# A change to a kernel

A Trainium2 kernel in Tile. Each change is traced through the code before it is run; then its result is given, and at the end why.

## The kernel

This version passes the check below.

~~~python
from contextlib import ExitStack
import concourse.bass as bass
import concourse.tile as tile
from concourse import mybir
from concourse._compat import with_exitstack
from concourse.masks import make_identity
FP = mybir.dt.float32
BF = mybir.dt.bfloat16
I32 = mybir.dt.int32
U16 = mybir.dt.uint16
AF = mybir.ActivationFunctionType
ALU = mybir.AluOpType
AX = mybir.AxisListType
PSUM = bass.MemoryType.PSUM
DVE = mybir.EngineType.DVE
P = 128
BIG = 1.0e30
def row_broadcast(ap, n):
    return bass.AP(tensor=ap.tensor, offset=ap.offset, ap=[[0, P], [1, n]])
@with_exitstack
def graph_block(
    ctx: ExitStack,
    tc: tile.TileContext,
    x: bass.AP,
    src: bass.AP,
    dst: bass.AP,
    gnn_W1: bass.AP,
    gnn_b1: bass.AP,
    gnn_W2: bass.AP,
    att_src: bass.AP,
    att_dst: bass.AP,
    gnn_b2: bass.AP,
    w_qkv: bass.AP,
    w_out: bass.AP,
    b_out: bass.AP,
    Wg: bass.AP,
    bg: bass.AP,
    f_W1: bass.AP,
    f_b1: bass.AP,
    f_W2: bass.AP,
    f_b2: bass.AP,
    out: bass.AP,
):
    nc = tc.nc
    N, D = x.shape
    E = src.shape[0]
    NX, _, H = f_W1.shape
    HEADS, DH = 8, 64
    INNER = HEADS * DH
    EPS = 1e-5
    NB = (N + P - 1) // P
    FULL = N // P
    LAST = N - FULL * P
    EP = 125
    EC = E // EP
    assert EP * EC == E and D == 2 * P and INNER == 4 * P and H == 4 * P
    G = 8
    NT = -(-((E + NB * (P - 1)) // P) // G) * G
    NGRP = NT // G
    NS = 8
    HT = NT // 2
    assert HT <= 512 and NB <= P
    def rows(i):
        return P if i < FULL else LAST
    const = ctx.enter_context(tc.tile_pool(name="const", bufs=1))
    keep = ctx.enter_context(tc.tile_pool(name="keep", bufs=1))
    dram = ctx.enter_context(tc.tile_pool(name="dram", bufs=1, space=bass.MemoryType.DRAM))
    ident = const.tile([P, P], FP, name="ident")
    make_identity(nc, ident)
    iota_f = const.tile([P, P], FP, name="iota_f")
    nc.gpsimd.iota(iota_f, pattern=[[1, P]], base=0, channel_multiplier=0, allow_small_or_imprecise_dtypes=True)
    iota_v = const.tile([P, P], FP, name="iota_v")
    nc.gpsimd.iota(iota_v, pattern=[[1, P]], base=P, channel_multiplier=0, allow_small_or_imprecise_dtypes=True)
    pcol = const.tile([P, 1], FP, name="pcol")
    nc.gpsimd.iota(pcol, pattern=[[0, 1]], base=0, channel_multiplier=1, allow_small_or_imprecise_dtypes=True)
    ones = const.tile([P, P], FP, name="ones")
    nc.vector.memset(ones, 1.0)
    eps_t = const.tile([P, 1], FP, name="eps_t")
    nc.vector.memset(eps_t, EPS)
    b1_bc = const.tile([P, D], FP, name="b1_bc")
    nc.scalar.dma_start(b1_bc, row_broadcast(gnn_b1, D))
    b2_bc = const.tile([P, D], FP, name="b2_bc")
    nc.scalar.dma_start(b2_bc, row_broadcast(gnn_b2, D))
    xres = keep.tile([P, NB, D], FP, name="xres")
    RW = D + 2
    dinv = keep.tile([P, NB], FP, name="dinv")
    srcidx = keep.tile([P, NT], I32, name="srcidx")
    dlx = keep.tile([P, NT], FP, name="dlx")
    pen = keep.tile([P, NT], FP, name="pen")
    blk_i = keep.tile([1, NT], I32, name="blk_i")
    OHT = keep.tile([NB, NT], FP, name="OHT")
    w2x = keep.tile([P, 2, D + 2], FP, name="w2x")
    ytab = dram.tile([N, D], FP, name="ytab")
    gtab = dram.tile([N, RW], FP, name="gtab")
    slots = [dram.tile([P * NT, 1], I32, name=f"slots{k}") for k in range(NS)]
    with ExitStack() as s1:
        edge = s1.enter_context(tc.tile_pool(name="edge", bufs=1))
        e2 = s1.enter_context(tc.tile_pool(name="e2", bufs=2))
        dense = s1.enter_context(tc.tile_pool(name="dense", bufs=1))
        d2 = s1.enter_context(tc.tile_pool(name="d2", bufs=2))
        ps1 = s1.enter_context(tc.tile_pool(name="ps1", bufs=1, space=PSUM))
        dst_i = edge.tile([EP, EC], I32, name="dst_i")
        nc.sync.dma_start(dst_i, dst.rearrange("(p c) -> p c", c=EC))
        src_i = edge.tile([EP, EC], I32, name="src_i")
        nc.sync.dma_start(src_i, src.rearrange("(p c) -> p c", c=EC))
        XL = 12
        for i in range(0, FULL, XL):
            nc.sync.dma_start(
                xres[:, i : i + XL, :], x[i * P : (i + XL) * P, :].rearrange("(i p) d -> p i d", p=P)
            )
        nc.sync.dma_start(xres[:LAST, FULL, :], x[FULL * P :, :])
        w1 = dense.tile([P, 2, D], FP, name="w1")
        nc.scalar.dma_start(w1, gnn_W1.rearrange("(k p) d -> p k d", p=P))
        nc.scalar.dma_start(w2x[:, :, 0:D], gnn_W2.rearrange("(k p) d -> p k d", p=P))
        att = dense.tile([P, 2, 2], FP, name="att")
        nc.scalar.dma_start(att[:, :, 0:1], att_src.rearrange("(k p x) -> p k x", p=P, x=1))
        nc.scalar.dma_start(att[:, :, 1:2], att_dst.rearrange("(k p x) -> p k x", p=P, x=1))
        wq = dense.tile([P, 4, D], FP, name="wq")
        nc.scalar.dma_start(wq, w_qkv[0:INNER, :].rearrange("(j p) c -> p j c", p=P))
        wo = dense.tile([P, 2, INNER], FP, name="wo")
        nc.scalar.dma_start(wo, w_out.rearrange("(o p) c -> p o c", p=P))
        bo = dense.tile([1, D], FP, name="bo")
        nc.scalar.dma_start(bo, b_out.rearrange("(x d) -> x d", x=1))
        merged = edge.tile([P, NT], I32, name="merged")
        nc.gpsimd.memset(merged, 0)
        for k in range(NS):
            nc.scalar.dma_start(slots[k].rearrange("(p t) x -> p (t x)", p=P), merged)
        blk_f = edge.tile([EP, EC], FP, name="blk_f")
        dl_i = edge.tile([EP, EC], I32, name="dl_i")
        dl_f = edge.tile([EP, EC], FP, name="dl_f")
        nc.vector.tensor_single_scalar(dl_i, dst_i, P - 1, op=ALU.bitwise_and)
        nc.vector.tensor_copy(dl_f, dl_i)
        nc.vector.tensor_single_scalar(dst_i, dst_i, 7, op=ALU.logical_shift_right)
        nc.vector.tensor_copy(blk_f, dst_i)
        pk = src_i
        nc.vector.tensor_scalar(pk, src_i, 8, P, op0=ALU.logical_shift_left, op1=ALU.bitwise_or)
        nc.vector.tensor_tensor(pk, pk, dl_i, op=ALU.bitwise_or)
        onesE = edge.tile([EP, EC], FP, name="onesE")
        nc.gpsimd.memset(onesE, 1.0)
        pos = edge.tile([EP, EC], FP, name="pos")
        nc.vector.memset(pos, 0.0)
        cnt = edge.tile([EP, NB], FP, name="cnt")
        for b in range(NB):
            oh = e2.tile([EP, EC], BF, name="oh")
            nc.vector.tensor_scalar(oh, blk_f, float(b), None, op0=ALU.is_equal)
            run = e2.tile([EP, EC], FP, name="run")
            nc.vector.tensor_tensor_scan(run, onesE, oh, 0.0, op0=ALU.mult, op1=ALU.add)
            nc.vector.copy_predicated(pos, oh.bitcast(U16), run)
            nc.scalar.copy(cnt[:, b : b + 1], run[:, EC - 1 : EC])
        upper = edge.tile([EP, EP], FP, name="upper")
        nc.vector.tensor_scalar(upper, iota_f[:EP, :EP], pcol[:EP], None, op0=ALU.is_gt)
        before = ps1.tile([EP, NB], FP, name="small")
        nc.tensor.matmul(before, upper, cnt, start=True, stop=True)
        base = edge.tile([EP, NB], FP, name="base")
        nc.vector.tensor_copy(base, before)
        total = ps1.tile([P, NB], FP, name="small")
        nc.tensor.matmul(total, ones[:EP, :], cnt, start=True, stop=True)
        nt_i = edge.tile([P, NB], I32, name="nt_i")
        nc.vector.tensor_scalar(nt_i, total, float(P - 1), None, op0=ALU.add)
        nc.vector.tensor_single_scalar(nt_i, nt_i, 7, op=ALU.logical_shift_right)
        bounds = edge.tile([P, 2, NB], FP, name="bounds")
        nt_f = edge.tile([P, NB], FP, name="nt_f")
        nc.vector.tensor_copy(nt_f, nt_i)
        nc.vector.tensor_tensor_scan(bounds[:, 1, :], ones[:, :NB], nt_f, 0.0, op0=ALU.mult, op1=ALU.add)
        nc.vector.tensor_sub(bounds[:, 0, :], bounds[:, 1, :], nt_f)
        nc.vector.scalar_tensor_tensor(
            base, bounds[:EP, 0, :], float(P), base, op0=ALU.mult, op1=ALU.add
        )
        nc.vector.tensor_scalar(base, base, -1.0, None, op0=ALU.add)
        for b in range(NB):
            oh = e2.tile([EP, EC], BF, name="oh")
            nc.vector.tensor_scalar(oh, blk_f, float(b), None, op0=ALU.is_equal)
            nc.vector.scalar_tensor_tensor(pos, oh, base[:, b : b + 1], pos, op0=ALU.mult, op1=ALU.add)
        pos_i = dst_i
        addr = edge.tile([EP, EC], I32, name="addr")
        nc.vector.tensor_copy(pos_i, pos)
        nc.vector.tensor_single_scalar(dl_i, pos_i, P - 1, op=ALU.bitwise_and)
        nc.vector.tensor_single_scalar(pos_i, pos_i, 7, op=ALU.logical_shift_right)
        nc.vector.scalar_tensor_tensor(addr, dl_i, float(NT), pos_i, op0=ALU.mult, op1=ALU.add)
        for c in range(EC):
            nc.gpsimd.indirect_dma_start(
                out=slots[c % NS][:, :],
                out_offset=bass.IndirectOffsetOnAxis(ap=addr[:, c : c + 1], axis=0),
                in_=pk[:, c : c + 1],
                in_offset=None,
            )
        nc.vector.memset(bounds[:, 1, NB - 1 : NB], 1.0e9)
        bcol = edge.tile([NB, 2], FP, name="bcol")
        for j in range(2):
            pt = ps1.tile([P, P], FP, name="small")
            nc.tensor.transpose(pt[:NB, :], bounds[:, j, :], ident)
            nc.vector.tensor_copy(bcol[:, j : j + 1], pt[:NB, 0:1])
        blk_t = edge.tile([P, NT], FP, name="blk_t")
        iota_t = blk_t[:NB, :]
        nc.gpsimd.iota(iota_t, pattern=[[1, NT]], base=0, channel_multiplier=0, allow_small_or_imprecise_dtypes=True)
        nc.vector.tensor_scalar(OHT, iota_t, bcol[:, 0:1], None, op0=ALU.is_ge)
        nc.vector.scalar_tensor_tensor(OHT, iota_t, bcol[:, 1:2], OHT, op0=ALU.is_lt, op1=ALU.mult)
        bval = edge.tile([NB, P], FP, name="bval")
        nc.vector.tensor_scalar(bval, ones[:NB, :], pcol[:NB], None, op0=ALU.mult)
        for h in range(2):
            pb = ps1.tile([P, HT], FP, name="small")
            nc.tensor.matmul(pb, bval, OHT[:, h * HT : (h + 1) * HT], start=True, stop=True)
            nc.vector.tensor_copy(blk_t[:, h * HT : (h + 1) * HT], pb)
        nc.vector.tensor_copy(blk_i, blk_t[0:1, :])
        nc.vector.memset(pen[:, 0:1], -BIG)
        nc.vector.tensor_tensor(pen[:, 1:], blk_t[:, 1:], blk_t[:, : NT - 1], op=ALU.not_equal)
        nc.vector.tensor_scalar(pen[:, 1:], pen[:, 1:], -BIG, None, op0=ALU.mult)
        iota_b = edge.tile([P, P], BF, name="iota_b")
        nc.vector.tensor_copy(iota_b, iota_f)
        deg = ps1.tile([P, NB], FP, name="deg")
        KD = 8
        for c0 in range(0, EC, KD):
            ohd = e2.tile([EP, KD, P], BF, name="ohd")
            ohb = e2.tile([EP, KD, NB], BF, name="ohb")
            nc.vector.tensor_tensor(
                ohb, iota_f[:EP, None, :NB].to_broadcast([EP, KD, NB]),
                blk_f[:, c0 : c0 + KD, None].to_broadcast([EP, KD, NB]), op=ALU.is_equal,
            )
            for k in range(KD):
                c = c0 + k
                nc.vector.tensor_scalar(ohd[:, k, :], iota_b[:EP], dl_f[:, c : c + 1], None, op0=ALU.is_equal)
                nc.tensor.matmul(deg, ohd[:, k, :], ohb[:, k, :], start=(c == 0), stop=(c == EC - 1))
        sdeg = edge.tile([P, NB], FP, name="sdeg")
        nc.scalar.activation(sdeg, deg, AF.Sqrt, bias=ones[:, 0:1], scale=1.0)
        nc.vector.reciprocal(dinv, sdeg)
        mv = dense.tile([P, NB, 2], FP, name="mv")
        nc.vector.memset(mv[:, NB - 1, :], 1.0)
        rstd = dense.tile([P, NB], FP, name="rstd")
        for i in range(NB):
            n = rows(i)
            st = d2.tile([P, 6], FP, name="st")
            nc.vector.bn_stats(st[:n], xres[:n, i, :])
            nc.vector.bn_aggr(mv[:n, i, :], st[:n])
        nc.scalar.activation(rstd, mv[:, :, 1], AF.Sqrt, bias=eps_t, scale=1.0)
        nc.vector.reciprocal(rstd, rstd)
        wkvT = dense.tile([P, 2, 2 * INNER], FP, name="wkvT")
        for j in range(8):
            wr = d2.tile([P, D], FP, name="wr")
            nc.scalar.dma_start(wr, w_qkv[INNER + j * P : INNER + (j + 1) * P, :])
            pt = ps1.tile([P, 2, P], FP, name="tp", bufs=2)
            for k in range(2):
                nc.tensor.transpose(pt[:, k, :], wr[:, k * P : (k + 1) * P], ident)
            nc.scalar.copy(wkvT[:, :, j * P : (j + 1) * P], pt)
        wmean = dense.tile([P, 2, 2 * HEADS], FP, name="wmean")
        for k in range(2):
            wk3 = wkvT[:, k, :].rearrange("p (h d) -> p h d", d=DH)
            nc.vector.tensor_reduce(wmean[:, k, :], wk3, AX.X, ALU.add)
            nc.vector.tensor_scalar(wmean[:, k, :], wmean[:, k, :], 1.0 / DH, None, op0=ALU.mult)
            nc.vector.tensor_tensor(
                wk3, wk3, wmean[:, k, :, None].to_broadcast([P, 2 * HEADS, DH]), op=ALU.subtract
            )
        woT = dense.tile([P, 4, D], FP, name="woT")
        for j in range(4):
            pt = ps1.tile([P, 2, P], FP, name="tp", bufs=2)
            for o in range(2):
                nc.tensor.transpose(pt[:, o, :], wo[:, o, j * P : (j + 1) * P], ident)
            nc.scalar.copy(woT[:, j, :], pt.rearrange("p o c -> p (o c)"))
        w2T = dense.tile([P, 2, D], FP, name="w2T")
        for o in range(2):
            pt = ps1.tile([P, 2, P], FP, name="tp", bufs=2)
            for k in range(2):
                nc.tensor.transpose(pt[:, k, :], w2x[:, k, o * P : (o + 1) * P], ident)
            nc.scalar.copy(w2T[:, o, :], pt.rearrange("p k c -> p (k c)"))
        for k in range(2):
            pa = ps1.tile([P, 2], FP, name="small")
            for o in range(2):
                nc.tensor.matmul(pa, w2T[:, o, k * P : (k + 1) * P], att[:, o, :], start=(o == 0), stop=(o == 1))
            nc.scalar.copy(w2x[:, k, D : D + 2], pa)
        def normed_T(i):
            n = rows(i)
            xn = d2.tile([P, D], FP, name="xn")
            nc.vector.tensor_scalar(
                xn[:n], xres[:n, i, :], mv[:n, i, 0:1], rstd[:n, i : i + 1], op0=ALU.subtract, op1=ALU.mult
            )
            pt = ps1.tile([P, 2, P], FP, name="tp", bufs=2)
            for k in range(2):
                nc.tensor.transpose(pt[:, k, :n], xn[:n, k * P : (k + 1) * P], ident[:n, :n])
            xnT = d2.tile([P, 2, P], FP, name="xnT")
            nc.scalar.copy(xnT[:, :, :n], pt[:, :, :n])
            return xnT
        dots = ps1.tile([P, 4, P], FP, name="dots")
        for i in range(NB):
            n = rows(i)
            xnT = normed_T(i)
            pw = ps1.tile([P, D], FP, name="xw")
            for k in range(2):
                nc.tensor.matmul(pw[:n], xnT[:, k, :n], w1[:, k, :], start=(k == 0), stop=(k == 1))
            y = d2.tile([P, D], FP, name="y")
            nc.vector.tensor_scalar(y[:n], pw[:n], dinv[:n, i : i + 1], None, op0=ALU.mult)
            nc.sync.dma_start(ytab[i * P : i * P + n, :], y[:n])
            kv = ps1.tile([P, 2, INNER], FP, name="kv")
            for k in range(2):
                for s in range(2):
                    nc.tensor.matmul(
                        kv[:n, s, :], xnT[:, k, :n], wkvT[:, k, s * INNER : (s + 1) * INNER],
                        start=(k == 0), stop=(k == 1),
                    )
            sq = d2.tile([P, 2, INNER], FP, name="sq")
            nc.scalar.activation(sq[:n], kv[:n], AF.Square)
            var = d2.tile([P, 2, HEADS], FP, name="var")
            nc.vector.tensor_reduce(
                var[:n].rearrange("p s h -> p (s h)"),
                sq[:n].rearrange("p s (h d) -> p (s h) d", d=DH), AX.X, ALU.add,
            )
            nc.vector.tensor_scalar(var[:n], var[:n], 1.0 / DH, EPS, op0=ALU.mult, op1=ALU.add)
            rr = d2.tile([P, HEADS], FP, name="rr")
            nc.vector.tensor_tensor(rr[:n], var[:n, 0, :], var[:n, 1, :], op=ALU.mult)
            nc.scalar.activation(rr[:n], rr[:n], AF.Sqrt)
            nc.vector.reciprocal(rr[:n], rr[:n])
            kk = d2.tile([P, INNER], FP, name="kk")
            nc.scalar.copy(kk[:n], kv[:n, 0, :])
            vv = d2.tile([P, INNER], FP, name="vv")
            nc.vector.tensor_tensor(
                vv[:n].rearrange("p (h d) -> p h d", d=DH),
                kv[:n, 1, :].rearrange("p (h d) -> p h d", d=DH),
                rr[:n, :, None].to_broadcast([n, HEADS, DH]), op=ALU.mult,
            )
            for j in range(4):
                nc.tensor.matmul(
                    dots[:, j, :], vv[:n, j * P : (j + 1) * P], kk[:n, j * P : (j + 1) * P],
                    start=(i == 0 and j == 0), stop=(i == NB - 1), skip_group_check=True,
                )
        dT = dense.tile([P, 4, P], FP, name="dT")
        nc.gpsimd.memset(dT, 0.0)
        for s in range(2):
            h = slice(s * DH, (s + 1) * DH)
            nc.vector.tensor_scalar(dT[h, :, h], dots[h, :, h], 1.0 / N, None, op0=ALU.mult)
        bp = dense.tile([P, 4, D], FP, name="bp")
        for j in range(4):
            pw = ps1.tile([P, D], FP, name="xw")
            nc.tensor.matmul(pw, dT[:, j, :], woT[:, j, :], start=True, stop=True)
            nc.scalar.copy(bp[:, j, :], pw)
        wm = dense.tile([P, 2, D], FP, name="wm")
        for k in range(2):
            pw = ps1.tile([P, D], FP, name="xw")
            for j in range(4):
                nc.tensor.matmul(pw, wq[:, j, k * P : (k + 1) * P], bp[:, j, :], start=(j == 0), stop=(j == 3))
            nc.scalar.copy(wm[:, k, :], pw)
        for i in range(NB):
            n = rows(i)
            xnT = normed_T(i)
            pw = ps1.tile([P, D], FP, name="xw")
            for k in range(2):
                nc.tensor.matmul(pw[:n], xnT[:, k, :n], wm[:, k, :], start=(k == 0), stop=False)
            nc.tensor.matmul(pw[:n], ones[0:1, :n], bo, start=False, stop=True)
            nc.vector.tensor_tensor(xres[:n, i, :], pw[:n], xres[:n, i, :], op=ALU.add)
        for k in range(NS):
            part = e2.tile([P, NT], I32, name="part")
            tc.keep_in_program_order(nc.sync.dma_start(part, slots[k].rearrange("(p t) x -> p (t x)", p=P)))
            if k == 0:
                tc.keep_in_program_order(nc.vector.tensor_copy(merged, part))
            else:
                tc.keep_in_program_order(nc.vector.tensor_tensor(merged, merged, part, op=ALU.bitwise_or))
        nc.vector.tensor_single_scalar(srcidx, merged, 8, op=ALU.logical_shift_right)
        nc.vector.tensor_single_scalar(merged, merged, 255, op=ALU.bitwise_and)
        nc.vector.tensor_copy(dlx, merged)
    def block_registers(g):
        _, v = nc.values_load_multi_w_load_instructions(
            blk_i[0:1, g * G : (g + 1) * G], engines=(DVE,), min_val=0, max_val=NB - 1,
            skip_runtime_bounds_check_because="each tile's block is a sum over a one-hot of NB blocks",
        )
        return v
    small = ctx.enter_context(tc.tile_pool(name="small", bufs=1))
    accp = tc.alloc_tile_pool(name="accp", bufs=1, side="right")
    acc = accp.tile([P, NB, RW], FP, name="acc")
    nc.vector.memset(acc[:, NB - 1, :], 0.0)
    nc.vector.memset(acc[:, :, 0:1], 1.0)
    nc.sync.dma_start(acc[:, :FULL, 1 : D + 1], ytab[: FULL * P, :].rearrange("(i p) d -> p i d", p=P))
    nc.sync.dma_start(acc[:LAST, FULL, 1 : D + 1], ytab[FULL * P :, :])
    with ExitStack() as s2:
        rp = s2.enter_context(tc.tile_pool(name="rp", bufs=3))
        sp = s2.enter_context(tc.tile_pool(name="sp", bufs=2))
        ps2 = s2.enter_context(tc.tile_pool(name="ps2", bufs=1, space=PSUM))
        for g in range(NGRP):
            R = rp.tile([P, G, D], FP, name="R")
            S = sp.tile([P, G, P], FP, name="S")
            blk = block_registers(g)
            for k in range(G):
                t = g * G + k
                nc.gpsimd.indirect_dma_start(
                    out=R[:, k, :], out_offset=None, in_=ytab[:, :],
                    in_offset=bass.IndirectOffsetOnAxis(ap=srcidx[:, t : t + 1], axis=0),
                )
            for k in range(G):
                t = g * G + k
                nc.vector.tensor_scalar(S[:, k, :], iota_v, dlx[:, t : t + 1], None, op0=ALU.is_equal)
                pa = ps2.tile([P, D], FP, name="agg", bufs=4)
                nc.tensor.matmul(pa, S[:, k, :], R[:, k, :], start=True, stop=True)
                a = acc[:, bass.ds(blk[k], 1), 1 : D + 1].rearrange("p x d -> p (x d)")
                nc.vector.tensor_tensor(a, pa, a, op=ALU.add)
        asad = sp.tile([P, 2, NB], FP, name="asad", bufs=1)
        nc.vector.memset(asad, 0.0)
        for i in range(NB):
            n = rows(i)
            h = sp.tile([P, D], FP, name="h")
            nc.vector.scalar_tensor_tensor(
                h, acc[:, i, 1 : D + 1], dinv[:, i : i + 1], b1_bc, op0=ALU.mult, op1=ALU.add
            )
            pt = ps2.tile([P, 2, P], FP, name="tp", bufs=2)
            for k in range(2):
                nc.tensor.transpose(pt[:, k, :], h[:, k * P : (k + 1) * P], ident)
            hT = sp.tile([P, 2, P], FP, name="hT")
            nc.scalar.activation(hT, pt, AF.Relu)
            pw = ps2.tile([P, D + 2], FP, name="pw", bufs=2)
            for k in range(2):
                nc.tensor.matmul(pw[:n], hT[:, k, :n], w2x[:, k, :], start=(k == 0), stop=(k == 1))
            nc.scalar.copy(acc[:n, i, 1:RW], pw[:n, 0 : D + 1])
            nc.vector.tensor_copy(asad[:n, :, i], pw[:n, D : D + 2])
            nc.sync.dma_start(gtab[i * P : i * P + n, :], acc[:n, i, :])
        lift = small.tile([P, 2, NT], FP, name="lift")
        for j in range(2):
            pt = ps2.tile([P, P], FP, name="tp", bufs=2)
            nc.tensor.transpose(pt[:NB, :], asad[:, j, :], ident)
            aT = sp.tile([NB, P], FP, name="aT")
            nc.vector.tensor_copy(aT, pt[:NB, :])
            for h in range(2):
                pl = ps2.tile([P, HT], FP, name="pw", bufs=2)
                nc.tensor.matmul(pl, aT, OHT[:, h * HT : (h + 1) * HT], start=True, stop=True)
                nc.scalar.copy(lift[:, j, h * HT : (h + 1) * HT], pl)
        low = sp.tile([P, 1], FP, name="low")
        nc.vector.tensor_reduce(low, asad[:, 0, :], AX.X, ALU.min)
        pt = ps2.tile([P, P], FP, name="tp", bufs=2)
        nc.tensor.transpose(pt[0:1, :], low, ident)
        low1 = sp.tile([1, 1], FP, name="low1")
        nc.vector.tensor_reduce(low1, pt[0:1, :], AX.X, ALU.min)
        nc.vector.tensor_scalar(low1, low1, -1.0, None, op0=ALU.add)
        pl = ps2.tile([P, 1], FP, name="pw", bufs=2)
        nc.tensor.matmul(pl, ones[0:1, :], low1, start=True, stop=True)
        lowb = small.tile([P, 1], FP, name="lowb")
        nc.vector.tensor_copy(lowb, pl)
    with ExitStack() as s3:
        rp = s3.enter_context(tc.tile_pool(name="rp3", bufs=3))
        sp = s3.enter_context(tc.tile_pool(name="sp3", bufs=2))
        ps3 = s3.enter_context(tc.tile_pool(name="ps3", bufs=1, space=PSUM))
        prevA = None
        for g in range(NGRP):
            ts = slice(g * G, (g + 1) * G)
            R = rp.tile([P, G, RW], FP, name="R")
            blk = block_registers(g)
            for k in range(G):
                t = g * G + k
                nc.gpsimd.indirect_dma_start(
                    out=R[:, k, :], out_offset=None, in_=gtab[:, :],
                    in_offset=bass.IndirectOffsetOnAxis(ap=srcidx[:, t : t + 1], axis=0),
                )
            ae = R[:, :, D + 1]
            asp = sp.tile([P, G], FP, name="asp")
            nc.vector.tensor_scalar(asp, ae, lowb, None, op0=ALU.subtract)
            W = sp.tile([P, G, P], FP, name="W")
            ST = sp.tile([P, G, P], FP, name="ST")
            mt = sp.tile([P, G], FP, name="mt")
            for h in range(0, G, 4):
                pt = ps3.tile([P, 4, P], FP, name="tp", bufs=2)
                for k in range(h, h + 4):
                    t = g * G + k
                    nc.vector.tensor_scalar(
                        W[:, k, :], iota_v, dlx[:, t : t + 1], asp[:, k : k + 1], op0=ALU.is_equal, op1=ALU.mult
                    )
                    nc.tensor.transpose(pt[:, k - h, :], W[:, k, :], ident)
                nc.vector.tensor_reduce(mt[:, h : h + 4], pt, AX.X, ALU.max)
                nc.scalar.activation(ST[:, h : h + 4, :], pt, AF.Sign)
            AM = sp.tile([P, 2, G], FP, name="AM")
            nc.vector.scalar_tensor_tensor(
                mt, mt, lowb, lift[:, 0, ts], op0=ALU.add, op1=ALU.max
            )
            nc.vector.tensor_tensor_scan(
                AM[:, 0, :], pen[:, ts], mt, 0.0 if prevA is None else prevA[:, 0, G - 1 : G],
                op0=ALU.add, op1=ALU.max,
            )
            if prevA is None:
                nc.vector.tensor_copy(AM[:, 1, 0:1], pen[:, 0:1])
            else:
                nc.vector.tensor_tensor(
                    AM[:, 1, 0:1], prevA[:, 0, G - 1 : G], pen[:, g * G : g * G + 1], op=ALU.add
                )
            nc.vector.tensor_tensor(
                AM[:, 1, 1:G], AM[:, 0, 0 : G - 1], pen[:, g * G + 1 : (g + 1) * G], op=ALU.add
            )
            nc.vector.tensor_tensor(AM[:, 1, :], AM[:, 1, :], lift[:, 0, ts], op=ALU.max)
            prevA = AM
            M = sp.tile([P, 2, G], FP, name="M")
            nc.vector.tensor_tensor(
                M, AM, lift[:, 1, None, ts].to_broadcast([P, 2, G]), op=ALU.add
            )
            nc.vector.scalar_tensor_tensor(M, M, 0.2, M, op0=ALU.mult, op1=ALU.max)
            corr = sp.tile([P, G], FP, name="corr")
            nc.vector.tensor_tensor(corr, M[:, 1, :], M[:, 0, :], op=ALU.subtract)
            nc.scalar.activation(corr, corr, AF.Exp)
            dm = sp.tile([P, G, 2], FP, name="dm")
            nc.vector.tensor_copy(dm[:, :, 0], lift[:, 1, ts])
            nc.vector.tensor_copy(dm[:, :, 1], M[:, 0, :])
            pe = ps3.tile([P, G, 2], FP, name="pe", bufs=2)
            for k in range(G):
                nc.tensor.matmul(pe[:, k, :], ST[:, k, :], dm[:, k, :], start=True, stop=True)
            z = sp.tile([P, G], FP, name="z")
            nc.vector.tensor_tensor(z, pe[:, :, 0], ae, op=ALU.add)
            nc.vector.scalar_tensor_tensor(z, z, 0.2, z, op0=ALU.mult, op1=ALU.max)
            nc.vector.tensor_tensor(z, z, pe[:, :, 1], op=ALU.subtract)
            nc.vector.tensor_scalar(z, z, 30.0, None, op0=ALU.min)
            nc.scalar.activation(z, z, AF.Exp)
            PW = sp.tile([P, G, P], FP, name="PW")
            for k in range(G):
                t = g * G + k
                nc.vector.tensor_scalar(
                    PW[:, k, :], iota_v, dlx[:, t : t + 1], z[:, k : k + 1], op0=ALU.is_equal, op1=ALU.mult
                )
                pa = ps3.tile([P, D + 1], FP, name="agg", bufs=4)
                nc.tensor.matmul(pa, PW[:, k, :], R[:, k, 0 : D + 1], start=True, stop=True)
                a = acc[:, bass.ds(blk[k], 1), 0 : D + 1].rearrange("p x d -> p (x d)")
                nc.vector.scalar_tensor_tensor(a, a, corr[:, k : k + 1], pa, op0=ALU.mult, op1=ALU.add)
    with ExitStack() as s4:
        wp = s4.enter_context(tc.tile_pool(name="wp", bufs=1))
        ps4 = s4.enter_context(tc.tile_pool(name="ps4", bufs=1, space=PSUM))
        HC = H // P
        fw1 = wp.tile([P, 2, NX, H], FP, name="fw1")
        fw2 = wp.tile([P, HC, NX, D], FP, name="fw2")
        for e in range(NX):
            nc.sync.dma_start(fw1[:, :, e, :], f_W1[e].rearrange("(k p) h -> p k h", p=P))
            nc.scalar.dma_start(fw2[:, :, e, :], f_W2[e].rearrange("(c p) d -> p c d", p=P))
        wgs = wp.tile([P, 2, NX], FP, name="wgs")
        nc.sync.dma_start(wgs, Wg.rearrange("(k p) e -> p k e", p=P))
        bg_bc = wp.tile([P, NX], FP, name="bg_bc")
        nc.sync.dma_start(bg_bc, row_broadcast(bg, NX))
        fb2 = wp.tile([NX, D], FP, name="fb2")
        nc.sync.dma_start(fb2, f_b2)
        b1r = wp.tile([NX * HC, P], FP, name="b1r")
        nc.sync.dma_start(b1r, f_b1.rearrange("e (c p) -> (e c) p", p=P))
        b1T = wp.tile([P, NX * HC], FP, name="b1T")
        pt = ps4.tile([P, 2, P], FP, name="tp")
        nc.tensor.transpose(pt[:, 0, : NX * HC], b1r, ident[: NX * HC, : NX * HC])
        nc.scalar.copy(b1T, pt[:, 0, : NX * HC])
        rs = wp.tile([P, NB], FP, name="rs")
        nc.vector.tensor_scalar(rs, acc[:, :, 0], 1e-16, None, op0=ALU.add)
        nc.vector.reciprocal(rs, rs)
        mv2 = wp.tile([P, NB, 2], FP, name="mv2")
        nc.vector.memset(mv2[:, NB - 1, :], 1.0)
        rstd2 = wp.tile([P, NB], FP, name="rstd2")
        with tc.tile_pool(name="xp", bufs=2) as xp:
            for i in range(NB):
                n = rows(i)
                h = xp.tile([P, D], FP, name="h")
                nc.vector.scalar_tensor_tensor(
                    h, acc[:, i, 1 : D + 1], rs[:, i : i + 1], b2_bc, op0=ALU.mult, op1=ALU.add
                )
                nc.vector.scalar_tensor_tensor(
                    xres[:n, i, :], h[:n], 0.0, xres[:n, i, :], op0=ALU.max, op1=ALU.add
                )
                st = xp.tile([P, 6], FP, name="st")
                nc.vector.bn_stats(st[:n], xres[:n, i, :])
                nc.vector.bn_aggr(mv2[:n, i, :], st[:n])
        accp.release()
        fp = s4.enter_context(tc.tile_pool(name="fp", bufs=2))
        nc.scalar.activation(rstd2, mv2[:, :, 1], AF.Sqrt, bias=eps_t, scale=1.0)
        nc.vector.reciprocal(rstd2, rstd2)
        iota8 = iota_f[:, None, 0:NX].to_broadcast([P, 4, NX])
        iota88 = wp.tile([P, 4, NX], FP, name="iota88")
        nc.vector.tensor_scalar(iota88, iota8, float(NX), None, op0=ALU.add)
        def first_max(gs, oh):
            m1 = fp.tile([P, 4], FP, name="m1")
            nc.vector.tensor_reduce(m1, gs, AX.X, ALU.max)
            eq = fp.tile([P, 4, NX], FP, name="eq")
            nc.vector.tensor_tensor(eq, gs, m1[:, :, None].to_broadcast([P, 4, NX]), op=ALU.is_equal)
            nc.vector.scalar_tensor_tensor(eq, eq, -float(NX), iota88, op0=ALU.mult, op1=ALU.add)
            nc.vector.tensor_reduce(m1, eq, AX.X, ALU.min)
            nc.vector.tensor_tensor(oh, iota8, m1[:, :, None].to_broadcast([P, 4, NX]), op=ALU.is_equal)
        for i0 in range(0, NB, 4):
            tiles = range(i0, min(i0 + 4, NB))
            wd = sum(rows(i) for i in tiles)
            x2T = fp.tile([P, 2, 4 * P], FP, name="x2T")
            pg = ps4.tile([P, 4, NX], FP, name="pg")
            gs = fp.tile([P, 4, NX], FP, name="gs")
            nc.gpsimd.memset(gs, 0.0)
            for i in tiles:
                n, j = rows(i), i - i0
                xn = fp.tile([P, D], FP, name="xn")
                nc.vector.tensor_scalar(
                    xn[:n], xres[:n, i, :], mv2[:n, i, 0:1], rstd2[:n, i : i + 1], op0=ALU.subtract, op1=ALU.mult
                )
                pt = ps4.tile([P, 2, P], FP, name="tp")
                for k in range(2):
                    nc.tensor.transpose(pt[:, k, :n], xn[:n, k * P : (k + 1) * P], ident[:n, :n])
                nc.vector.tensor_copy(x2T[:, :, j * P : j * P + n], pt[:, :, :n])
                for k in range(2):
                    nc.tensor.matmul(
                        pg[:n, j, :], x2T[:, k, j * P : j * P + n], wgs[:, k, :], start=(k == 0), stop=(k == 1)
                    )
                nc.vector.tensor_tensor(gs[:n, j, :], pg[:n, j, :], bg_bc[:n], op=ALU.add)
            oh1 = fp.tile([P, 4, NX], FP, name="oh1")
            first_max(gs, oh1)
            nc.vector.scalar_tensor_tensor(gs, oh1, -BIG, gs, op0=ALU.mult, op1=ALU.add)
            oh2 = fp.tile([P, 4, NX], FP, name="oh2")
            first_max(gs, oh2)
            nc.vector.tensor_tensor(oh1, oh1, oh2, op=ALU.add)
            ob = fp.tile([P, 4, D], FP, name="ob")
            for i in tiles:
                n, j = rows(i), i - i0
                pt = ps4.tile([P, 2, P], FP, name="tp")
                nc.tensor.transpose(pt[:NX, 0, :n], oh1[:n, j, :], ident[:n, :n])
                mT = fp.tile([NX, P], FP, name="mT")
                nc.vector.tensor_copy(mT[:, :n], pt[:NX, 0, :n])
                py = ps4.tile([P, D], FP, name="py", bufs=3)
                nc.tensor.matmul(py[:n], mT[:, :n], fb2, start=True, stop=True)
                nc.vector.tensor_tensor(ob[:n, j, :], py[:n], xres[:n, i, :], op=ALU.add)
            for e in range(NX):
                hT = fp.tile([P, HC, 4 * P], FP, name="hT")
                for c in range(HC):
                    ph = ps4.tile([P, 4 * P], FP, name="ph", bufs=3)
                    for k in range(2):
                        nc.tensor.matmul(
                            ph[:, :wd], fw1[:, k, e, c * P : (c + 1) * P], x2T[:, k, :wd],
                            start=(k == 0), stop=(k == 1),
                        )
                    nc.scalar.activation(
                        hT[:, c, :wd], ph[:, :wd], AF.Gelu, bias=b1T[:, e * HC + c : e * HC + c + 1], scale=1.0
                    )
                for i in tiles:
                    n, j = rows(i), i - i0
                    py = ps4.tile([P, D], FP, name="py", bufs=3)
                    for c in range(HC):
                        nc.tensor.matmul(
                            py[:n], hT[:, c, j * P : j * P + n], fw2[:, c, e, :], start=(c == 0), stop=(c == HC - 1)
                        )
                    nc.vector.scalar_tensor_tensor(
                        ob[:n, j, :], py[:n], oh1[:n, j, e : e + 1], ob[:n, j, :], op0=ALU.mult, op1=ALU.add
                    )
            if i0 + 4 <= FULL:
                nc.sync.dma_start(
                    out[i0 * P : (i0 + 4) * P, :].rearrange("(i p) d -> p i d", p=P), ob
                )
            else:
                for i in tiles:
                    n, j = rows(i), i - i0
                    nc.sync.dma_start(out[i * P : i * P + n, :], ob[:n, j, :])
_INS = [
    "x", "src", "dst", "L0_gnn_W1", "L0_gnn_b1", "L0_gnn_W2", "L0_gnn_att_src", "L0_gnn_att_dst", "L0_gnn_b2",
    "L0_mix_w_qkv", "L0_mix_w_out", "L0_mix_b_out", "L0_ffn_Wg", "L0_ffn_bg", "L0_ffn_W1", "L0_ffn_b1",
    "L0_ffn_W2", "L0_ffn_b2",
]
_OUTS = [((6250, 256), "float32")]
def kernel(**inputs):
    import numpy as _np
    import concourse.bacc as _bacc
    import concourse.tile as _tile
    from concourse import mybir as _mybir
    from concourse.bass_utils import run_bass_kernel_spmd as _run
    nc = _bacc.Bacc("TRN2", target_bir_lowering=False, num_devices=1)
    arrays, args = {}, []
    for name in _INS:
        a = _np.ascontiguousarray(inputs[name])
        arrays[f"in_{name}_dram"] = a
        args.append(nc.dram_tensor(f"in_{name}_dram", a.shape, _mybir.dt.from_np(a.dtype), kind="ExternalInput").ap())
    for i, (shape, dtype) in enumerate(_OUTS):
        dt = _mybir.dt.from_np(_np.dtype(dtype))
        args.append(nc.dram_tensor(f"out_{i}_dram", shape, dt, kind="ExternalOutput").ap())
    with _tile.TileContext(nc) as tc:
        graph_block(tc, *args)
    r = _run(nc, [arrays], core_ids=[0])
    got = tuple(r.results[0][f"out_{i}_dram"] for i in range(len(_OUTS)))
    return got[0]
~~~

## The check

Each version is built for the chip and then run in the instruction-level simulator with its race detector on. The run must end, and the outputs must be finite and agree with the reference within bounds. A version can fail by a data race, a semaphore race, a deadlock, NaN or inf, wrong values, a read of memory that it has not written, or a refusal by the build. The simulator fills memory that was never written with NaN and refuses most reads of bytes that still belong to an earlier tile. Tile gives a tile its slot at its first write; tiles of one tag take their slots in the order in which the code first writes them, while other ready work may be reordered; a deadlock over slots is found when the kernel is built.

## Change 1, to the kernel above

~~~diff
--- before.py
+++ after.py
@@ -13,6 +13,8 @@
 AX = mybir.AxisListType
 PSUM = bass.MemoryType.PSUM
 DVE = mybir.EngineType.DVE
+ACT = mybir.EngineType.Activation
+SP = mybir.EngineType.SP
 P = 128
 BIG = 1.0e30
 def row_broadcast(ap, n):
@@ -60,6 +62,9 @@
     NS = 8
     HT = NT // 2
     assert HT <= 512 and NB <= P
+    PAIR = 2 * P
+    NPAIR = (2 * N + NX * (PAIR - 1)) // PAIR
+    NSLOT = NPAIR * PAIR
     def rows(i):
         return P if i < FULL else LAST
     const = ctx.enter_context(tc.tile_pool(name="const", bufs=1))
@@ -512,11 +517,6 @@
         wp = s4.enter_context(tc.tile_pool(name="wp", bufs=1))
         ps4 = s4.enter_context(tc.tile_pool(name="ps4", bufs=1, space=PSUM))
         HC = H // P
-        fw1 = wp.tile([P, 2, NX, H], FP, name="fw1")
-        fw2 = wp.tile([P, HC, NX, D], FP, name="fw2")
-        for e in range(NX):
-            nc.sync.dma_start(fw1[:, :, e, :], f_W1[e].rearrange("(k p) h -> p k h", p=P))
-            nc.scalar.dma_start(fw2[:, :, e, :], f_W2[e].rearrange("(c p) d -> p c d", p=P))
         wgs = wp.tile([P, 2, NX], FP, name="wgs")
         nc.sync.dma_start(wgs, Wg.rearrange("(k p) e -> p k e", p=P))
         bg_bc = wp.tile([P, NX], FP, name="bg_bc")
@@ -525,10 +525,10 @@
         nc.sync.dma_start(fb2, f_b2)
         b1r = wp.tile([NX * HC, P], FP, name="b1r")
         nc.sync.dma_start(b1r, f_b1.rearrange("e (c p) -> (e c) p", p=P))
-        b1T = wp.tile([P, NX * HC], FP, name="b1T")
+        b1T = wp.tile([P, HC, NX], FP, name="b1T")
         pt = ps4.tile([P, 2, P], FP, name="tp")
         nc.tensor.transpose(pt[:, 0, : NX * HC], b1r, ident[: NX * HC, : NX * HC])
-        nc.scalar.copy(b1T, pt[:, 0, : NX * HC])
+        nc.scalar.copy(b1T, pt[:, 0, : NX * HC].rearrange("p (e c) -> p c e", c=HC))
         rs = wp.tile([P, NB], FP, name="rs")
         nc.vector.tensor_scalar(rs, acc[:, :, 0], 1e-16, None, op0=ALU.add)
         nc.vector.reciprocal(rs, rs)
@@ -552,85 +552,165 @@
         fp = s4.enter_context(tc.tile_pool(name="fp", bufs=2))
         nc.scalar.activation(rstd2, mv2[:, :, 1], AF.Sqrt, bias=eps_t, scale=1.0)
         nc.vector.reciprocal(rstd2, rstd2)
-        iota8 = iota_f[:, None, 0:NX].to_broadcast([P, 4, NX])
-        iota88 = wp.tile([P, 4, NX], FP, name="iota88")
+        xs = dram.tile([NSLOT, D], FP, name="xs")
+        ys = dram.tile([NSLOT, D], FP, name="ys")
+        NG = NB * NX
+        gp = s4.enter_context(tc.tile_pool(name="gp", bufs=1))
+        gs = gp.tile([P, NB, NX], FP, name="gs")
+        nc.vector.memset(gs[:, NB - 1, :], 0.0)
+        def normed(i):
+            n = rows(i)
+            xn = fp.tile([P, D], FP, name="xn", bufs=4)
+            nc.vector.tensor_scalar(
+                xn[:n], xres[:n, i, :], mv2[:n, i, 0:1], rstd2[:n, i : i + 1], op0=ALU.subtract, op1=ALU.mult
+            )
+            return xn
+        for i in range(NB):
+            n = rows(i)
+            xn = normed(i)
+            pt = ps4.tile([P, 2, P], FP, name="tp")
+            for k in range(2):
+                nc.tensor.transpose(pt[:, k, :n], xn[:n, k * P : (k + 1) * P], ident[:n, :n])
+            x2T = fp.tile([P, 2, P], FP, name="x2T")
+            nc.scalar.copy(x2T[:, :, :n], pt[:, :, :n])
+            pg = ps4.tile([P, NX], FP, name="pg")
+            for k in range(2):
+                nc.tensor.matmul(pg[:n], x2T[:, k, :n], wgs[:, k, :], start=(k == 0), stop=(k == 1))
+            nc.vector.tensor_tensor(gs[:n, i, :], pg[:n], bg_bc[:n], op=ALU.add)
+        iota8 = iota_f[:, None, 0:NX].to_broadcast([P, NB, NX])
+        iota88 = gp.tile([P, NB, NX], FP, name="iota88")
         nc.vector.tensor_scalar(iota88, iota8, float(NX), None, op0=ALU.add)
-        def first_max(gs, oh):
-            m1 = fp.tile([P, 4], FP, name="m1")
+        m1 = gp.tile([P, NB], FP, name="m1")
+        eq = gp.tile([P, NB, NX], FP, name="eq")
+        def first_max(oh):
             nc.vector.tensor_reduce(m1, gs, AX.X, ALU.max)
-            eq = fp.tile([P, 4, NX], FP, name="eq")
-            nc.vector.tensor_tensor(eq, gs, m1[:, :, None].to_broadcast([P, 4, NX]), op=ALU.is_equal)
+            nc.vector.tensor_tensor(eq, gs, m1[:, :, None].to_broadcast([P, NB, NX]), op=ALU.is_equal)
             nc.vector.scalar_tensor_tensor(eq, eq, -float(NX), iota88, op0=ALU.mult, op1=ALU.add)
             nc.vector.tensor_reduce(m1, eq, AX.X, ALU.min)
-            nc.vector.tensor_tensor(oh, iota8, m1[:, :, None].to_broadcast([P, 4, NX]), op=ALU.is_equal)
-        for i0 in range(0, NB, 4):
-            tiles = range(i0, min(i0 + 4, NB))
-            wd = sum(rows(i) for i in tiles)
-            x2T = fp.tile([P, 2, 4 * P], FP, name="x2T")
-            pg = ps4.tile([P, 4, NX], FP, name="pg")
-            gs = fp.tile([P, 4, NX], FP, name="gs")
-            nc.gpsimd.memset(gs, 0.0)
-            for i in tiles:
-                n, j = rows(i), i - i0
-                xn = fp.tile([P, D], FP, name="xn")
-                nc.vector.tensor_scalar(
-                    xn[:n], xres[:n, i, :], mv2[:n, i, 0:1], rstd2[:n, i : i + 1], op0=ALU.subtract, op1=ALU.mult
-                )
+            nc.vector.tensor_tensor(oh, iota8, m1[:, :, None].to_broadcast([P, NB, NX]), op=ALU.is_equal)
+        oh1 = gp.tile([P, NB, NX], FP, name="oh1")
+        oh2 = gp.tile([P, NB, NX], FP, name="oh2")
+        mask = gp.tile([P, NB, NX], FP, name="mask")
+        first_max(oh1)
+        nc.vector.scalar_tensor_tensor(gs, oh1, -BIG, gs, op0=ALU.mult, op1=ALU.add)
+        first_max(oh2)
+        nc.vector.tensor_tensor(mask, oh1, oh2, op=ALU.add)
+        valid = gp.tile([P, 1], FP, name="valid")
+        nc.vector.tensor_single_scalar(valid, pcol, float(LAST), op=ALU.is_lt)
+        nc.vector.tensor_scalar(mask[:, NB - 1, :], mask[:, NB - 1, :], valid, None, op0=ALU.mult)
+        upper4 = gp.tile([P, P], FP, name="upper4")
+        nc.vector.tensor_scalar(upper4, iota_f, pcol, None, op0=ALU.is_gt)
+        mflat = mask.rearrange("p i e -> p (i e)")
+        before4 = ps4.tile([P, NB, NX], FP, name="py", bufs=3)
+        nc.tensor.matmul(before4.rearrange("p i e -> p (i e)"), upper4, mflat, start=True, stop=True)
+        total4 = ps4.tile([P, NB, NX], FP, name="py", bufs=3)
+        nc.tensor.matmul(total4.rearrange("p i e -> p (i e)"), ones, mflat, start=True, stop=True)
+        tot = gp.tile([P, NX, NB], FP, name="tot")
+        nc.vector.tensor_copy(tot, total4.rearrange("p i e -> p e i"))
+        go = gp.tile([P, NX, NB], FP, name="go")
+        nc.vector.memset(go, 1.0)
+        nc.vector.memset(go[:, :, 0:1], 0.0)
+        cum = gp.tile([P, NX, NB], FP, name="cum")
+        nc.vector.tensor_tensor_scan(
+            cum.rearrange("p e i -> p (e i)"), go.rearrange("p e i -> p (e i)"), tot.rearrange("p e i -> p (e i)"),
+            0.0, op0=ALU.mult, op1=ALU.add,
+        )
+        np_i = gp.tile([P, NX], I32, name="np_i")
+        nc.vector.tensor_scalar(np_i, cum[:, :, NB - 1], float(PAIR - 1), None, op0=ALU.add)
+        nc.vector.tensor_single_scalar(np_i, np_i, 8, op=ALU.logical_shift_right)
+        np_f = gp.tile([P, NX], FP, name="np_f")
+        nc.vector.tensor_copy(np_f, np_i)
+        pend = gp.tile([P, NX], FP, name="pend")
+        nc.vector.tensor_tensor_scan(pend, ones[:, :NX], np_f, 0.0, op0=ALU.mult, op1=ALU.add)
+        pbase = gp.tile([P, NX], FP, name="pbase")
+        nc.vector.tensor_sub(pbase, pend, np_f)
+        nc.vector.tensor_sub(cum, cum, tot)
+        nc.vector.scalar_tensor_tensor(
+            cum, pbase[:, :, None].to_broadcast([P, NX, NB]), float(PAIR), cum, op0=ALU.mult, op1=ALU.add
+        )
+        slot = gp.tile([P, NB, NX], FP, name="slot")
+        nc.vector.tensor_tensor(slot, before4, cum.rearrange("p e i -> p i e"), op=ALU.add)
+        slot_i = []
+        for s, oh in enumerate((oh1, oh2)):
+            nc.vector.tensor_tensor(eq, oh, slot, op=ALU.mult)
+            nc.vector.tensor_reduce(m1, eq, AX.X, ALU.add)
+            si = gp.tile([P, NB], I32, name=f"slot{s}")
+            nc.vector.tensor_copy(si, m1)
+            slot_i.append(si)
+        pe_f = gp.tile([1, NPAIR, NX], FP, name="pe_f")
+        nc.vector.tensor_tensor(
+            pe_f, iota_f[0:1, 0:NPAIR, None].to_broadcast([1, NPAIR, NX]),
+            pend[0:1, None, :].to_broadcast([1, NPAIR, NX]), op=ALU.is_ge,
+        )
+        pe_s = gp.tile([1, NPAIR], FP, name="pe_s")
+        nc.vector.tensor_reduce(pe_s, pe_f, AX.X, ALU.add)
+        pe_i = gp.tile([1, NPAIR], I32, name="pe_i")
+        nc.vector.tensor_scalar(pe_i, pe_s, float(NX - 1), None, op0=ALU.min)
+        for i in range(NB):
+            n = rows(i)
+            xn = normed(i)
+            for s in range(2):
+                put = nc.gpsimd.indirect_dma_start(
+                    out=xs[:, :], out_offset=bass.IndirectOffsetOnAxis(ap=slot_i[s][:n, i : i + 1], axis=0),
+                    in_=xn[:n, :], in_offset=None,
+                )
+                tc.declare_no_dep(put.ins, group="put", reason="slots are distinct")
+                tc.add_to_no_dep_group("put", put.ins)
+        for i in range(NB):
+            n = rows(i)
+            pt = ps4.tile([P, 2, P], FP, name="tp")
+            nc.tensor.transpose(pt[:NX, 0, :n], mask[:n, i, :], ident[:n, :n])
+            mT = fp.tile([NX, P], FP, name="mT")
+            nc.scalar.copy(mT[:, :n], pt[:NX, 0, :n])
+            py = ps4.tile([P, D], FP, name="py", bufs=3)
+            nc.tensor.matmul(py[:n], mT[:, :n], fb2, start=True, stop=True)
+            nc.vector.tensor_tensor(xres[:n, i, :], py[:n], xres[:n, i, :], op=ALU.add)
+        for q in range(NPAIR):
+            _, (e,) = nc.values_load_multi_w_load_instructions(
+                pe_i[0:1, q : q + 1], engines=(SP, ACT), min_val=0, max_val=NX - 1,
+                skip_runtime_bounds_check_because="each pair's expert is clamped to the last",
+            )
+            w1q = fp.tile([P, 2, H], FP, name="w1q", bufs=3)
+            nc.sync.dma_start(w1q, f_W1[bass.ds(e, 1)].rearrange("x (k p) h -> p (x k) h", p=P))
+            w2q = fp.tile([P, HC, D], FP, name="w2q", bufs=3)
+            nc.sync.dma_start(w2q, f_W2[bass.ds(e, 1)].rearrange("x (c p) d -> p (x c) d", p=P))
+            xg = fp.tile([P, 2, D], FP, name="xg", bufs=3)
+            nc.sync.dma_start(xg, xs[q * PAIR : (q + 1) * PAIR, :].rearrange("(j p) d -> p j d", p=P))
+            xT = fp.tile([P, 2, PAIR], FP, name="xT")
+            for j in range(2):
                 pt = ps4.tile([P, 2, P], FP, name="tp")
                 for k in range(2):
-                    nc.tensor.transpose(pt[:, k, :n], xn[:n, k * P : (k + 1) * P], ident[:n, :n])
-                nc.vector.tensor_copy(x2T[:, :, j * P : j * P + n], pt[:, :, :n])
+                    nc.tensor.transpose(pt[:, k, :], xg[:, j, k * P : (k + 1) * P], ident)
+                nc.vector.tensor_copy(xT[:, :, j * P : (j + 1) * P], pt)
+            hT = fp.tile([P, HC, PAIR], FP, name="hT")
+            for c in range(HC):
+                ph = ps4.tile([P, PAIR], FP, name="ph", bufs=3)
                 for k in range(2):
                     nc.tensor.matmul(
-                        pg[:n, j, :], x2T[:, k, j * P : j * P + n], wgs[:, k, :], start=(k == 0), stop=(k == 1)
+                        ph, w1q[:, k, c * P : (c + 1) * P], xT[:, k, :], start=(k == 0), stop=(k == 1)
                     )
-                nc.vector.tensor_tensor(gs[:n, j, :], pg[:n, j, :], bg_bc[:n], op=ALU.add)
-            oh1 = fp.tile([P, 4, NX], FP, name="oh1")
-            first_max(gs, oh1)
-            nc.vector.scalar_tensor_tensor(gs, oh1, -BIG, gs, op0=ALU.mult, op1=ALU.add)
-            oh2 = fp.tile([P, 4, NX], FP, name="oh2")
-            first_max(gs, oh2)
-            nc.vector.tensor_tensor(oh1, oh1, oh2, op=ALU.add)
-            ob = fp.tile([P, 4, D], FP, name="ob")
-            for i in tiles:
-                n, j = rows(i), i - i0
-                pt = ps4.tile([P, 2, P], FP, name="tp")
-                nc.tensor.transpose(pt[:NX, 0, :n], oh1[:n, j, :], ident[:n, :n])
-                mT = fp.tile([NX, P], FP, name="mT")
-                nc.vector.tensor_copy(mT[:, :n], pt[:NX, 0, :n])
+                nc.scalar.activation(
+                    hT[:, c, :], ph, AF.Gelu, bias=b1T[:, c, bass.ds(e, 1)], scale=1.0
+                )
+            yb = fp.tile([P, 2, D], FP, name="yb")
+            for j in range(2):
                 py = ps4.tile([P, D], FP, name="py", bufs=3)
-                nc.tensor.matmul(py[:n], mT[:, :n], fb2, start=True, stop=True)
-                nc.vector.tensor_tensor(ob[:n, j, :], py[:n], xres[:n, i, :], op=ALU.add)
-            for e in range(NX):
-                hT = fp.tile([P, HC, 4 * P], FP, name="hT")
                 for c in range(HC):
-                    ph = ps4.tile([P, 4 * P], FP, name="ph", bufs=3)
-                    for k in range(2):
-                        nc.tensor.matmul(
-                            ph[:, :wd], fw1[:, k, e, c * P : (c + 1) * P], x2T[:, k, :wd],
-                            start=(k == 0), stop=(k == 1),
-                        )
-                    nc.scalar.activation(
-                        hT[:, c, :wd], ph[:, :wd], AF.Gelu, bias=b1T[:, e * HC + c : e * HC + c + 1], scale=1.0
+                    nc.tensor.matmul(
+                        py, hT[:, c, j * P : (j + 1) * P], w2q[:, c, :], start=(c == 0), stop=(c == HC - 1)
                     )
-                for i in tiles:
-                    n, j = rows(i), i - i0
-                    py = ps4.tile([P, D], FP, name="py", bufs=3)
-                    for c in range(HC):
-                        nc.tensor.matmul(
-                            py[:n], hT[:, c, j * P : j * P + n], fw2[:, c, e, :], start=(c == 0), stop=(c == HC - 1)
-                        )
-                    nc.vector.scalar_tensor_tensor(
-                        ob[:n, j, :], py[:n], oh1[:n, j, e : e + 1], ob[:n, j, :], op0=ALU.mult, op1=ALU.add
-                    )
-            if i0 + 4 <= FULL:
-                nc.sync.dma_start(
-                    out[i0 * P : (i0 + 4) * P, :].rearrange("(i p) d -> p i d", p=P), ob
-                )
-            else:
-                for i in tiles:
-                    n, j = rows(i), i - i0
-                    nc.sync.dma_start(out[i * P : i * P + n, :], ob[:n, j, :])
+                nc.vector.tensor_copy(yb[:, j, :], py)
+            nc.sync.dma_start(ys[q * PAIR : (q + 1) * PAIR, :].rearrange("(j p) d -> p j d", p=P), yb)
+        for i in range(NB):
+            n = rows(i)
+            for s in range(2):
+                yg = fp.tile([P, D], FP, name=f"yg{s}", bufs=3)
+                nc.gpsimd.indirect_dma_start(
+                    out=yg[:n, :], out_offset=None, in_=ys[:, :],
+                    in_offset=bass.IndirectOffsetOnAxis(ap=slot_i[s][:n, i : i + 1], axis=0),
+                )
+                nc.vector.tensor_tensor(xres[:n, i, :], yg[:n], xres[:n, i, :], op=ALU.add)
+            nc.sync.dma_start(out[i * P : i * P + n, :], xres[:n, i, :])
 _INS = [
     "x", "src", "dst", "L0_gnn_W1", "L0_gnn_b1", "L0_gnn_W2", "L0_gnn_att_src", "L0_gnn_att_dst", "L0_gnn_b2",
     "L0_mix_w_qkv", "L0_mix_w_out", "L0_mix_b_out", "L0_ffn_Wg", "L0_ffn_bg", "L0_ffn_W1", "L0_ffn_b1",
~~~

### Trace

1. Hunks in order.
 - Names `ACT` and `SP` are added.
 - Constants `PAIR`, `NPAIR` and `NSLOT` are added.
 - Resident `fw1`/`fw2` and their loads are removed.
 - `b1T` becomes `[P, HC, NX]`, filled through a permuted view of the `tp` PSUM tile.
 - DRAM tiles `xs` and `ys` `[NSLOT, D]` are added in pool `dram`. Pool `gp` holds `gs`, `eq`, `m1`, the one-hots, `mask`, the counts and the slot tiles.
 - Gating runs over all NB tiles at once, with PSUM tags `tp`, `pg`, `py`.
 - Slots come from two matmuls and scans. Rows of `xn` are scattered into `xs` under no-dep group "put".
 - A loop over pairs loads weights by a register expert, reads `xs`, and writes `ys`.
 - A last loop gathers `ys` by `slot_i`, adds into `xres`, and stores `out`.

2. Constants. N = 6250 from `_OUTS`, so FULL = 48, LAST = 106, NB = 49. `HC` = 512/128 = 4. NX is not printed in the inputs; the name `iota8` points to 8, which is used below. 2N = 12500. `NPAIR` = (12500 + 2040) // 256 = 14540 // 256 = 56, and `NSLOT` = 14336. The sum of ceil(c_e/256) is at most 56, so every real slot fits.

3. PSUM: `tp` 1, `pg` 1, `py` 3, `ph` 3, which makes 8 banks. `before4` is 49·8 = 392 fp32 = 1568 bytes, under one 2 KiB bank. `ph` is 256 fp32. This fits. In SBUF, 64 KiB of resident weights (fw1 32, fw2 32) leave, as does `ob`, and 24 KiB of `w1q`/`w2q` arrive, with the `gp` tiles, `xg`, `yb` and the `yg` tiles among others; a total is not formed here, but it likely fits.

4. Is `b1T` permuted correctly? `b1r` row is e·4 + c. After the transpose, the view "p (e c) -> p c e" puts (e, c) at `b1T[:, c, e]`, and the read is `b1T[:, c, bass.ds(e, 1)]`, a `[P, 1]` operand on ScalarE whose register is loaded for ACT. The two agree. The weight loads sit on `nc.sync`, for which SP is loaded. Shapes: `f_W1[ds]` "x (k p) h -> p (x k) h" gives [128, 2, 512], matching `w1q`. `f_W2` gives [128, 4, 256], matching `w2q`.

5. Gating on the last tile: rows 106 to 127 of `gs[:, 48, :]` are zeroed by `nc.vector.memset(gs[:, NB - 1, :], 0.0)`, and the other 48 tiles are written in full. `mv2` rows were set to 1.0 in the kept code. Rows past LAST of `mask` are cleared by `valid`, since pcol < 106 gives 1 or 0. These reads are finite.

6. Slots. `upper4[k, m]` is m > k, so `before4[m]` counts earlier rows. The scan resets at i = 0 through `go` = 0: state·0 + tot. Then `cum - tot` is exclusive. `pbase·256` is added. For i = 0, e = 0, the first token gets slot 0. For e = 1 with c_0 = 1600, pend[0] = 7, so base is 1792. Multiplying by `oh` and reducing by add selects a single value, below 2^24 and exact. For rows past LAST the value is unused, because the scatter takes `slot_i[s][:n, ...]`. `tensor_tensor(slot, before4, ...)` has a single PSUM input, which VectorE may take. The distinctness claim holds: two experts differ per token, and ranks differ within one expert.

7. Pair to expert: `pe_f` is q >= pend[e], summed over e. With pend[0] = 7, q = 6 gives 0 and q = 7 gives 1. For q beyond pend[7] the sum is 8, clamped to 7. The register stays within 0..7.

8. Are group "put" writes ordered before the reads of `xs`? Members of the group lose edges to each other; the reader `nc.sync.dma_start(xg, ...)` is not a member. How the tracker keeps all 98 writers for that reader is not in the printed lines. This is left open, with some weight as a race.

9. Who writes each row of `xs` before `xg` reads it? The only writer is the scatter, 2 rows per token, 12500 rows in all. The reader covers `xs[q * PAIR : (q + 1) * PAIR, :]` for q = 0..55, all 14336 rows. At least 14336 − 12500 = 1836 rows have no writer, whatever the routing. With c_0 = 1600 as above, slots 1600 to 1791 are unwritten, and q = 6 reads slots 1536 to 1791, of which 192 are never written. No memset or zero DMA targets `xs`. The edge table `slots` by contrast was zeroed through `merged` before its scatter. So the padding rows hold the simulator's NaN, and the DMA into `xg` reads them.

10. Does the NaN stay harmless? In `nc.tensor.transpose(pt[:, k, :], xg[:, j, ...], ident)` a padding slot is a contraction row. The Trainium skill's tensor engine page describes the transpose as `out = in.T @ identity` with transpose mode on. Taken as arithmetic, NaN·0 spoils every column of `pt`, the real tokens included. Taken as a pure move, NaN keeps to its own column, and then the padding columns of `xT` enter the `ph` matmuls, the Gelu, the `py` matmuls and `yb`, and land in padding rows of `ys`. The last gather reads real slots only, so in that reading the output could stay finite. Even so, the NaN rows are read along the way, and the check likely counts that.

11. Does any schedule avoid it? The count in step 9 does not depend on order or on data; the last pair or an expert boundary always has padding. The clamp in step 7 even keeps surplus pairs running, with all 256 rows unwritten.

12. Remaining places. `ys` is written in all 14336 rows before the gather, through tracked DRAM accesses. The `xn` tag has 4 slots, each first written by VectorE and freed by its transposes or puts. `out` is stored from `xres[:n]`, after both adds. `fb2` enters once, through the mask over both chosen experts, as before; the old code also weighted by 0/1 only, so the arithmetic agrees.

13. Weighing. Certain on every schedule: padding rows of `xs` are unwritten and are read as NaN by the pair loop. Possible only: lost ordering through group "put". The forecast is a failure by NaN appearing on the way, from q at the first expert boundary, with the unwritten read as its root and the nearest alternative label.

Verdict before the run: it produces NaN or inf (chance of passing: 10 in 100).

### Result

The version produced NaN or inf.

~~~text
NonfiniteError: xs_30124 has 46592 nan elements, 71.09375%
~~~

## Trying a fix

Step 9 found this: a pair's `xs` read is 256 × 256 = 65536 elements; 46592 NaN (71.09375%) are 182 whole rows beside 74 written ones, padding of one expert. A repair must write every `xs` row before the scatter; zeros at the source also cover surplus pairs.

~~~diff
--- before.py
+++ after.py
@@ -557,4 +557,8 @@
         NG = NB * NX
         gp = s4.enter_context(tc.tile_pool(name="gp", bufs=1))
+        zrow = gp.tile([P, 2, D], FP, name="zrow")
+        nc.vector.memset(zrow, 0.0)
+        for q in range(NPAIR):
+            nc.sync.dma_start(xs[q * PAIR : (q + 1) * PAIR, :].rearrange("(j p) d -> p j d", p=P), zrow)
         gs = gp.tile([P, NB, NX], FP, name="gs")
         nc.vector.memset(gs[:, NB - 1, :], 0.0)
~~~

The 56 zero stores cover all 14336 rows, so padding stays finite through the pair loop. `zrow` adds 2 KiB per partition, well below the weight space freed. The new risk is order: each put must land after the zeros. Zero stores lie outside group "put", so their edges should remain, and a wait on the Pool queue also holds back later puts. The reader's edges to all 98 puts, step 8's open point, remain the larger doubt. Chance of passing: 77 in 100.

The patched version passed the check.

The run confirms that the zero stores remove the unwritten reads; the patched version was not run on a chip. The fault is cured at its source and the change stays whole. The patch adds 56 stores, which have to land before the puts. The "must" before the patch is too strict: only the rows that no put writes need a fill, and they need it before the pairs read them. The code shows no second place to mend, since `ys` is stored in full. The pass does not show how the reader keeps its edges to the puts.

## Why change 1 failed

The deciding rule is the check's: memory that was never written holds NaN. `np_i` rounds each expert's count up to whole pairs, so block reads of `xs` take in slots that no put fills. Before the change no padded table stood here: `x2T` stayed on chip, and `ph[:, :wd]` and `x2T[:, k, :wd]` kept the matmuls to written columns.

On a chip the padding would hold leftover bytes. If the fp32 transpose adds `in.T @ identity` as arithmetic, a NaN there spoils real tokens of the pair; if it only moves data, they stay sound. Which of the two holds is left open here, so harm is unclear (not run).

The trace in hindsight. The forecast was right. Step 9 decided it, by setting the rows that the puts write against the rows that the pairs read and finding no fill of `xs`. Step 2 took NX = 8 from the name `iota8`, a guess. Step 8 left the "put" group open; the patched version keeps those declarations and passes the check, which settles nothing about the chip. Step 10's question, whether NaN crosses into real columns, stays open: the check stopped on `xs` itself, and with zeros in the padding it no longer arises.

To carry over. When a change scatters rows into a padded DRAM table and later reads whole blocks of it, compare rows written with rows read, and look for a fill of the padding before the first read.
